# A change to a kernel

A Trainium2 kernel in raw Bass for eight cores. Each change is traced through the code before it is run; then its result is given, and at the end why.

## The inputs

From the reference program:

~~~python
kernel_name = 'mk_seq_preln_d4_jaxref_r8_8fc7a2'
~~~

The reference program's inputs, by name, type and shape, before any split over the cores:

~~~text
L0_attn_x: float32 [4, 512, 128]
L0_attn_g1: float32 [128]
L0_attn_b1: float32 [128]
L0_attn_Wqkv_a: float32 [128, 384]
L0_attn_bqkv_a: float32 [384]
L0_attn_Wp_a: float32 [128, 128]
L0_attn_bp_a: float32 [128]
L0_attn_Wqkv_s: float32 [128, 384]
L0_attn_bqkv_s: float32 [384]
L0_attn_Wo_s: float32 [128, 128]
L0_attn_bo_s: float32 [128]
L0_attn_Wo: float32 [128, 128]
L0_attn_bo: float32 [128]
L0_attn_gm: float32 [128]
L0_attn_bm: float32 [128]
L0_attn_W1: float32 [128, 512]
L0_attn_b1m: float32 [512]
L0_attn_W2: float32 [512, 128]
L0_attn_b2m: float32 [128]
L0_ffn_gate_w: float32 [8, 128]
L0_ffn_experts_gate_up: float32 [8, 352, 128]
L0_ffn_experts_down: float32 [8, 128, 176]
L0_ffn_shared_gate_w: float32 [352, 128]
L0_ffn_shared_up_w: float32 [352, 128]
L0_ffn_shared_down_w: float32 [128, 352]
L0_ffn_shared_expert_gate_w: float32 [1, 128]
L1_attn_ln_g: float32 [128]
L1_attn_ln_b: float32 [128]
L1_attn_qkv_w: float32 [384, 128]
L1_attn_qkv_b: float32 [384]
L1_attn_gate_w: float32 [128, 128]
L1_attn_gate_b: float32 [128]
L1_attn_proj_w: float32 [128, 128]
L1_attn_proj_b: float32 [128]
L1_ffn_gate_w: float32 [16, 128]
L1_ffn_gate_bias: float32 [16]
L1_ffn_Wg: float32 [16, 64, 128]
L1_ffn_Wu: float32 [16, 64, 128]
L1_ffn_Wd: float32 [16, 128, 64]
L1_ffn_Ws_g: float32 [128, 128]
L1_ffn_Ws_u: float32 [128, 128]
L1_ffn_Ws_d: float32 [128, 128]
L2_attn_ln_w: float32 [128]
L2_attn_ln_b: float32 [128]
L2_attn_Wi: float32 [64, 128]
L2_attn_bi: float32 [64]
L2_attn_Wf: float32 [64, 128]
L2_attn_bf: float32 [64]
L2_attn_Wz: float32 [64, 128]
L2_attn_bz: float32 [64]
L2_attn_Wo: float32 [64, 128]
L2_attn_bo: float32 [64]
L2_attn_Wp: float32 [128, 64]
L2_attn_bp: float32 [128]
L2_ffn_W_fc: float32 [512, 128]
L2_ffn_W_proj: float32 [128, 512]
L3_attn_wq: float32 [128, 128]
L3_attn_bq: float32 [128]
L3_attn_wk: float32 [128, 128]
L3_attn_bk: float32 [128]
L3_attn_wv: float32 [128, 128]
L3_attn_bv: float32 [128]
L3_attn_wo: float32 [128, 128]
L3_attn_bo: float32 [128]
L3_ffn_router_w: float32 [128, 8]
L3_ffn_router_b: float32 [8]
L3_ffn_w1: float32 [8, 128, 512]
L3_ffn_b1: float32 [8, 512]
L3_ffn_gate: float32 [8, 512]
L3_ffn_w2: float32 [8, 512, 128]
L3_ffn_b2: float32 [8, 128]
L3_ffn_sw1: float32 [128, 256]
L3_ffn_sb1: float32 [256]
L3_ffn_sgate: float32 [256]
L3_ffn_sw2: float32 [256, 128]
L3_ffn_sb2: float32 [128]
L3_ffn_shared_weight: float32 []
L3_ffn_ln_g: float32 [128]
L3_ffn_ln_b: float32 [128]
~~~

## The kernel

This version passes the check below. Parts that the changes do not touch are left out, as marked.

~~~python
from contextlib import ExitStack
import numpy as np
import concourse.bass as bass
from concourse import mybir
F32 = mybir.dt.float32
BF16 = mybir.dt.bfloat16
ALU = mybir.AluOpType
ACT = mybir.ActivationFunctionType
AX = mybir.AxisListType
P = 128
B, L, D, H = 4, 512, 128, 16
CORES = 8
# ... lines 13 to 15 left out
HALVES = 2
TPH = NT // HALVES
HALF = L // HALVES
OWN = L // CORES_PER_SEQ
OWN_TILES = OWN // P
VW = 32
GROUPS = H // 4
SCALE = float(E) ** -0.5
NEG = -1e30
# ... lines 25 to 30 stand in the diff
def stacked_rows(g):
    first = 64 * (g // 4) + g % 4
    return slice(first, first + 4 * E, 4)
MOE = {"L0": dict(blocks=14, experts=8, table=9, topk=2),
       "L1": dict(blocks=9, experts=16, table=17, topk=4),
       "L3": dict(blocks=34, experts=8, table=9, topk=2)}
# ... lines 37 to 40 left out
class Wall:
    def __init__(self):
        self.at, self.parts, self.n = {}, [], 0
    def put(self, name, array):
# ... lines 45 to 48 left out
        self.parts.append(array)
        self.n += array.shape[1]
    def array(self, rows, dtype):
        out = np.zeros((rows, self.n), dtype)
        for (at, n, r), a in zip(self.at.values(), self.parts):
# ... lines 54 to 59 left out
def constants():
    f = Wall()
    f.put("ident", np.eye(P, dtype=np.float32))
    r, c = np.arange(P)[:, None], np.arange(P)[None, :]
    f.put("causal", (r <= c).astype(np.float32))
    block = np.repeat(r // E == np.arange(H)[None, :], VW, 1).astype(np.float32)
    f.put("block", block)
    f.put("one_of_four", (r % 32 // E == np.arange(4)[None, :]).astype(np.float32))
    pick = np.zeros((2, P, 4 * E), np.float32)
# ... lines 69 to 77 left out
    below = (np.arange(4)[None, :] < np.arange(4)[:, None]).astype(np.float32)
# ... lines 79 to 86 left out
    nothing = np.full((P, P), NEG)
# ... lines 88 to 208 left out
    for core in range(CORES):
# ... lines 210 to 222 left out
def program(nc, T, at, shapes):
    with ExitStack() as ctx:
        def sb(name, shape, dt=F32):
            return ctx.enter_context(nc.sbuf_tensor(name, shape, dt))
# ... lines 227 to 232 left out
        def S(name):
            if name in ONCE:
                return ONCE[name]
            if name not in phase["sems"]:
                phase["sems"][name] = phase["open"].enter_context(nc.semaphore(name.replace(".", "_")))
            return phase["sems"][name]
# ... lines 239 to 241 left out
        def end_phase(last=False):
# ... lines 243 to 246 left out
            numbers = sorted(x.num for x in phase["sems"].values())
# ... lines 248 to 250 left out
        PS = ctx.enter_context(nc.psum_tensor("PS", [P, 8, 512], F32))
# ... lines 252 to 258 left out
        NTT = sb("NTT", [P, L])
        T0 = sb("T0", [P, L])
        T1 = sb("T1", [P, L])
        T2 = sb("T2", [P, L])
        T3 = sb("T3", [P, L])
# ... lines 264 to 272 left out
        PR = sb("PR", [P, 8, 512])
        SM = PR[:, 4:6, :]
        N_WALL = {n: shapes["w" + n][1] for n in ("L0", "L1", "L2", "L3")}
        WALL = {n: sb("wall_" + n, [P, N_WALL[n]]) for n in ("L0", "L1", "L3")}
        assert N_WALL["L2"] <= N_WALL["L0"]
        WALL["L2"] = WALL["L0"][:, 0:N_WALL["L2"]]
        N_INTO, N_DOWN = ({n: shapes[kind + n][1] for n in MOE} for kind in ("in", "down"))
        EARLY = sb("EARLY", [P, N_INTO["L0"] + N_DOWN["L0"]])
        assert N_DOWN["L3"] <= N_INTO["L0"] + N_DOWN["L0"]
        INTO = {"L0": EARLY[:, 0:N_INTO["L0"]], "L1": sb("into_L1", [P, N_INTO["L1"]]),
                "L3": sb("into_L3", [P, N_INTO["L3"]])}
        DOWN = {"L0": EARLY[:, N_INTO["L0"]:], "L1": sb("down_L1", [P, N_DOWN["L1"]]), "L3": EARLY[:, 0:N_DOWN["L3"]]}
        HOT = {n: sb("hot_" + n, list(shapes["hot" + n]), BF16) for n in MOE}
        CF = sb("CF", [P, shapes["cf"][1]])
        CB = sb("CB", [P, shapes["cb"][1]], BF16)
        ROWS = sb("ROWS", [1, shapes["rows"][1]])
        CT = sb("CT", [51, L], BF16)
        C32 = sb("C32", [9, OWN])
        GM = sb("GM", [P, NT])
# ... lines 292 to 297 stand in the diff
        MP = sb("MP", [P, 2, 3 * 8], BF16)
        MR = sb("MR", [3 * 8, P], BF16)
        CW = sb("CW", [P, NT, 17])
        CWR = sb("CWR", [P, NT, 17])
        CP = sb("CP", [P, NT * 3 * 17], BF16)
        b1g = sb("b1g", [P, MOE["L3"]["blocks"]])
        vec = sb("vec", [P, 4])
# ... lines 305 to 313 left out
        def w(layer, name, a=0, b=None):
            o, n, r = at[layer][name]
            return WALL[layer][0:r, o + a:o + (n if b is None else b)]
# ... lines 317 to 319 left out
        def cb(name):
            o, n, r = at["cb"][name]
            return CB[:, o:o + n]
# ... lines 323 to 327 left out
        def half(h):
            return slice(HALF * h, HALF * (h + 1))
# ... lines 330 to 333 left out
        def hbank(i):
            return PS[:, i, 0:HALF]
# ... lines 336 to 340 left out
        NORMS = {
# ... lines 342 to 363 left out
        def wait_norm(eng, k, n):
            eng.wait_ge(S("norm_in"), TURNED_AT[k] + n)
        def vector_norm(v, k, link, before=None):
            src, nt, _ = NORMS[k]
            for hf in range(HALVES):
                if before:
                    before(hf)
                for t in half_tiles(nt, hf):
                    v.bn_stats(stats[:, t, :], src[:, t, :]).then_inc(S("norm_stats"), 1)
                v.wait_ge(S("norm_stats"), TILES_AT[k] + nt // HALVES * (hf + 1))
                for t in half_tiles(nt, hf):
                    v.bn_aggr(moments[:, t, :], stats[:, t, :]).then_inc(S("norm_moments"), 1)
                v.wait_ge(S("norm_moments"), TILES_AT[k] + nt // HALVES * (hf + 1))
                ts = slice(nt // HALVES * hf, nt // HALVES * (hf + 1))
                for which in RSTDS[k]:
                    if which == "first":
                        i = v.tensor_scalar(small[:, 0, ts], moments[:, ts, 1], EPS, None, ALU.add)
                    else:
                        i = v.tensor_scalar(small[:, 4, ts], moments[:, ts, 1], 1.0 + EPS, EPS * EPS, ALU.mult, ALU.add)
                    i.then_inc(S("norm_var"), 1)
            for pos, which in enumerate(RSTDS[k]):
                dst = A2 if which == "second" else tok(T1) if k == "n0m" else A
                rstd = 5 if which == "second" else 1
                for hf in range(HALVES):
                    v.wait_ge(S("norm_rstd"), RSTD_AT[k] + len(RSTDS[k]) * hf + pos + 1)
                    for t in half_tiles(nt, hf):
                        v.tensor_scalar(dst[:, t, :], src[:, t, :], moments[:, t, 0:1], small[:, rstd, t:t + 1],
                                        ALU.subtract, ALU.mult).then_inc(S(k + "_" + which), 1)
        def gpsimd_norm(g, k):
            nt, n = NORMS[k][1], len(RSTDS[k])
            for hf in range(HALVES):
                ts = slice(nt // HALVES * hf, nt // HALVES * (hf + 1))
                g.wait_ge(S("norm_var"), RSTD_AT[k] + n * (hf + 1))
                if n == 1:
                    var, factor = (0, 1) if RSTDS[k] == ("first",) else (4, 5)
                    i = g.tensor_tensor(small[:, factor, ts], small[:, var, ts], small[:, 7, ts], ALU.pow)
                else:
# ... lines 401 to 408 stand in the diff
                pe.matmul(bank(b), cb("ident"), cb("mask_k"), start=True, stop=True, skip_group_check=True)
        def tensor_norm(pe, k, between=None):
            _, nt, results = NORMS[k]
            if k in WARM:
                keep_warm(pe, k, {"n3": 3, "n2": 7}.get(k, 6))
            if between:
                between()
            for s, (src, _, affine) in enumerate(results):
                for hf in range(HALVES):
                    pe.wait_ge(S(k + ("_second" if src is A2 else "_first")), nt // HALVES * (hf + 1))
                    for i, t in enumerate(half_tiles(nt, hf)):
                        last = pe.transpose(PS[:, 2 * s + hf, tile(i)], src[:, t, :], cf("ident"))
                    last.then_inc(S("norm_turned"), 1)
                    if hf == 0 and k in ("n0f", "n1f", "n2f", "n3"):
                        keep_warm(pe, "between", 3 if k == "n3" else 6)
        def scalar_ready(link, fn):
            link(link.eng.activation(vec[:, 1:2], small[:, 7, 0:1], fn))
        def scalar_norm(act, k):
            _, nt, results = NORMS[k]
            for s, (_, dst, affine) in enumerate(results):
                for hf in range(HALVES):
# ... lines 430 to 432 left out
                    if affine is None:
                        i = act.activation(dst[:, cols], turned, ACT.Copy)
                    else:
                        i = act.activation(dst[:, cols], turned, ACT.Identity, bias=affine[1], scale=affine[0])
                    i.then_inc(S("norm_in"), 1)
        LAYER = {"a": "L0", "s": "L0", "l": "L1", "f": "L3"}
        FROM = {"a": "n0", "s": "n0", "l": "n1", "f": "n3"}
# ... lines 440 to 446 left out
        def tensor_values(pe, a, hf):
            if a == "s":
                pe.wait_ge(S("a.v_in"), hf + 1)
            pe.matmul(hbank(4 + hf), row("ones"), row_by(a + "_bv", TPH), start=True, stop=True,
                      skip_group_check=True)
# ... lines 452 to 455 left out
        def tensor_qkv(pe, a):
# ... lines 457 to 464 left out
            if a == "l":
                for hf in range(HALVES):
                    wait_norm(pe, "n1", hf + 1)
# ... lines 468 to 517 left out
        def scalar_qk(act, a):
# ... lines 519 to 524 left out
            def made(hf):
                for i in makes(a, hf):
                    n = count(a, hf, i)
                    dst, e, src = (T0, T1)[i][:, half(hf)], (T2, T3)[i][:, half(hf)], hbank(2 * i + hf)
                    bias = w(lay, a + ("_bq", "_bk")[i])
                    if a == "l":
                        act.wait_ge(S("l.z"), n)
                        act.activation(e, dst, ACT.Exp).then_inc(S("l.e"), 1)
                        act.wait_ge(S("l.e"), n)
                        act.activation(dst, dst, ACT.Relu).then_inc(S("l.relu"), 1)
# ... lines 535 to 538 left out
            def made_s(i):
                act.wait_ge(S("a.p2"), both("a", 1))
                act.wait_ge(S("s.qk"), i + 1)
                if i == 0:
                    act.wait_ge(S("s.bias"), 1)
                bias, scale = (vec[:, 2:3], SCALE) if i == 0 else (w(lay, "s_bk"), 1.0)
# ... lines 545 to 583 left out
        def third_parts(eng, a, hf):
            for i in makes(a, hf):
                eng.wait_ge(S(a + ".p1"), count(a, hf, i))
                eng.tensor_tensor(parts_of(a, i, 2)[:, half(hf)], (T2, T3)[i][:, half(hf)],
                                  parts_of(a, i, 1)[:, half(hf)], ALU.subtract).then_inc(S(a + ".p2"), 1)
        def gpsimd_parts(g, chain, step):
            def elu(hf, i):
# ... lines 591 to 594 left out
                g.tensor_tensor(dst, e, dst, ALU.add).then_inc(S("s.f"), 1)
# ... lines 596 to 605 left out
        def vector_qk(v, a, link):
            lay = LAYER[a]
            if a == "s":
                v.tensor_scalar(vec[:, 2:3], w("L0", "s_bq"), SCALE, None, ALU.mult).then_inc(S("s.bias"), 1)
            if a == "f":
                wait_norm(v, "n3", 2)
                link(v.tensor_scalar(QN[:, :], NTT[:, half(0)], OWN_IN[:, 0:1], None, ALU.mult))
                v.scalar_tensor_tensor(out=QN[:, :], in0=NTT[:, half(1)], scalar=OWN_IN[:, 1:2], in1=QN[:, :],
                                       op0=ALU.mult, op1=ALU.add).then_inc(S("f.own"), 1)
            def gated(hf):
# ... lines 616 to 621 left out
                for i, (dst, bias) in enumerate(((T0, "_bq"), (T1, "_bk"))):
                    v.wait_ge(S("l.qk"), count(a, hf, i))
                    v.scalar_tensor_tensor(out=dst[:, hs], in0=hbank(2 * i + hf), scalar=w(lay, a + bias),
                                           in1=T3[:, hs], op0=ALU.add, op1=ALU.mult).then_inc(S("l.z"), 1)
            def elu(hf):
                hs = half(hf)
                for i, dst in enumerate((T0, T1)):
                    v.wait_ge(S(a + ".relu"), count(a, hf, i))
                    v.scalar_tensor_tensor(out=dst[:, hs], in0=(T2, T3)[i][:, hs], scalar=1.0, in1=dst[:, hs],
                                           op0=ALU.min, op1=ALU.add).then_inc(S(a + ".f"), 1)
# ... lines 632 to 655 left out
        def stack(eng, a, by, stages=range(4)):
            if a == "a" and by != "ACT":
                eng.wait_ge(S("zero_a"), 2)
            for stage, g in ISSUED[a][by]:
# ... lines 660 to 671 left out
                eng.dma_start(to, parts).then_inc(S(a + f".stacked{hf}{part}_{by}"), 16)
        def wait_stacked(eng, a, stage):
            hf, part = STAGES[a][stage]
            for by, issued in ISSUED[a].items():
                n = sum(of == stage for of, _ in issued)
                if n:
                    eng.wait_ge(S(a + f".stacked{hf}{part}_{by}"), 16 * n)
        STEPS, UNITS = 8, 4
# ... lines 680 to 682 left out
        LEAD, TURN = {"a": 10, "f": 11}, {"a": 3, "f": 2}
# ... lines 684 to 689 left out
        def score_1(pe, a, n):
# ... lines 691 to 695 left out
            if a == "a":
                lo = 1 if t == 0 else 0
                for j in range(2):
                    h = first + 2 * u + j
                    last = pe.matmul(PS[:, b, 256 * j + 128 * lo:256 * (j + 1)], QS[a][:, h, tile(t)],
                                     KS[a][:, h, P * (t - 1 + lo):P * (t + 1)], start=True, stop=True,
                                     skip_group_check=True)
# ... lines 703 to 705 left out
            last.then_inc(S(a + ".s1"), 1)
        def max_1(v, a, n):
# ... lines 708 to 710 left out
            v.wait_ge(S(a + ".s1"), n + 1)
# ... lines 712 to 725 left out
        def gpsimd_max(g, a, chain):
            n = HEADS[a]
            for step in range(STEPS):
# ... lines 729 to 736 left out
                g.tensor_tensor(out[2], left, out[1], ALU.subtract).then_inc(S(a + ".m_parts"), 1)
# ... lines 738 to 746 left out
        def copy_max(act, a, step):
# ... lines 748 to 751 left out
            act.activation(MR[0:r, :], bank(7).bitcast(BF16)[0:r, 0:P], ACT.Copy).then_inc(S(a + ".m_rows"), 1)
# ... lines 753 to 758 left out
        def score_2(pe, a, n):
# ... lines 760 to 766 left out
            if a == "a":
                pe.matmul(bank(b), cb("ident"), cb("mask_k0" if t == 0 else "mask_k"), start=True, stop=True,
                          skip_group_check=True)
# ... lines 770 to 781 left out
        def exp_2(act, a, n):
# ... lines 783 to 785 left out
            act.activation(PR[:, n % 8, :], bank(3 + n % 2), ACT.Exp, scale=SCALE).then_inc(S(a + ".exp"), 1)
# ... lines 787 to 818 left out
        def steps(a):
            for s in range(-LEAD[a], ALL_UNITS):
                one = s + LEAD[a]
                turn = one // UNITS - 1 if one % UNITS == TURN[a] and one >= UNITS and one // UNITS <= STEPS else None
                if a == "a" and one // UNITS == 1:
                    turn = 0 if one == UNITS else None
# ... lines 825 to 901 left out
                last = pe.transpose(k_turned(a, hf)[:, tile(t)], T1[:, tile(TPH * hf + t)], cf("ident"))
# ... lines 903 to 910 left out
        def tensor_linear_products(pe, a, i):
# ... lines 912 to 920 left out
            if i == 2 and a == "s":
                pe.wait_ge(S("a.ot"), 2)
# ... lines 923 to 926 left out
        def tensor_linear_start(pe, a):
# ... lines 928 to 931 left out
            if a == "s":
                tensor_turn_k(pe, a, 1)
                pe.wait_ge(S("a.ot"), 1)
            for i in range(GROUPS):
                tensor_linear_products(pe, a, i)
        def tensor_linear(pe, a):
# ... lines 938 to 963 left out
            for n in range(NT):
                if a == "s" and n == 1:
                    pe.wait_ge(S("a.ot"), 3)
# ... lines 967 to 981 left out
        def tensor_proj(pe, hf):
            wait_ot(pe, "a", hf)
            pe.matmul(PS[:, 6, half(hf)], w("L0", "Wp_a"), OT[:, half(hf)], start=True, stop=True
                      ).then_inc(S("a.proj"), 1)
        def vector_k_turned(v, a, hf):
            v.wait_ge(S(a + ".k_turned"), hf + 1)
            v.tensor_copy(T2[:, half(hf)], k_turned(a, hf)).then_inc(S(a + ".k_in"), 1)
# ... lines 989 to 1026 left out
        def scalar_linear(act, a):
            def raw(n):
# ... lines 1029 to 1034 left out
                act.activation(RAW, bank(PRODUCTS[i % 4]), ACT.Copy).then_inc(S(a + ".raw"), 1)
            raw(0)
            for n in range(NT):
                act.wait_ge(S(a + ".pv"), GROUPS * (n + 1))
                act.activation(BIG[:, :, tile(n)], bank(2 + n % 2).rearrange("p (g q) -> p g q", g=GROUPS),
                               ACT.Identity, bias=cf("eps_" + a)).then_inc(S(a + ".out"), 1)
                if n < NT - 1:
                    raw(n + 1)
                if a == "s" and n == 0:
                    act.wait_ge(S("a.proj"), HALVES)
                    act.activation(flat(A2), bank(6), ACT.Identity, bias=w("L0", "bp_a")).then_inc(S("a.sum"), 1)
# ... lines 1046 to 1049 left out
        def wait_ot(eng, a, hf):
            eng.wait_ge(S(a + ".ot"), {"a": (1, 3), "f": (1, 2), "s": (2, 4), "l": (2, 4)}[a][hf])
# ... lines 1052 to 1060 left out
        def tensor_gather(pe, a, step):
            first, n = GATHERS[a][step][2:]
            pe.wait_ge(S(a + ".out"), GROUPS * (first + n) if a == "f" else first + n)
            if a in LINEAR:
# ... lines 1065 to 1068 left out
                else:
                    pe.wait_ge(S(a + ".ot"), step)
# ... lines 1071 to 1082 left out
        def vector_gather(v, a, step, link):
# ... lines 1084 to 1087 left out
            v.tensor_tensor(OT[:, cols], gathered(a, step)[0], inverse, ALU.mult
                            ).then_inc(S(a + ".ot"), 1)
        def tensor_bias(pe, bias, hf, nt=NT):
            per = nt // HALVES
            pe.matmul(PS[:, 4 + hf, 0:P * per], row("ones"), row_by(bias, per), start=True, stop=True,
                      skip_group_check=True)
        def tensor_back(pe, name, bias, lhs, rhs, depth=1, ready=None, nt=NT, late=(), early=False):
# ... lines 1095 to 1099 left out
            for hf in range(HALVES):
# ... lines 1101 to 1104 left out
                for t in range(per):
                    for k in range(depth):
                        last = pe.matmul(PS[:, 4 + hf, tile(t)], lhs(k, per * hf + t), rhs(k),
                                         start=(not bias and t == 0 and k == 0), stop=True,
                                         skip_group_check=True)
                last.then_inc(S(name), 1)
        def vector_back(v, name, dst, other, link, hf, nt=NT):
# ... lines 1112 to 1140 left out
        def copy_weights(act, m, b):
            t3, n = 3 * MOE[m]["table"], P * TILES[m]
            act.wait_ge(S(m + ".ct_turned"), 1)
            act.activation(CT[0:t3, 0:n], bank(b).bitcast(BF16)[0:t3, 0:n], ACT.Copy).then_inc(S(m + ".ct_in"), 1)
# ... lines 1145 to 1225 left out
        def add_y(pe, m, hf):
            pe.wait_ge(S(m + ".y"), hf + 1)
            for i, t in enumerate(half_tiles(NT, hf)):
                last = pe.matmul(PS[:, TOKEN_BANKS[hf], tile(i)], T0[:, tile(t)], cf("ident"), start=False, stop=True,
                                 skip_group_check=True)
# ... lines 1231 to 1268 left out
        def scalar_copy_y(act, m):
            act.wait_ge(S(m + ".down"), PAIRS - 1 if m == "L3" else MOE[m]["blocks"] - BY_TOKEN)
            for hf in range(HALVES):
                cols = half_of(TILES[m], hf)
                act.activation(T0[:, cols], bank(Y_BANK)[:, cols], ACT.Copy).then_inc(S(m + ".y"), 1)
# ... lines 1274 to 1283 left out
        def tensor_experts_3(pe):
            t3, E1 = 3 * MOE["L3"]["table"], MOE["L3"]["table"]
            tensor_router(pe, "L3")
# ... lines 1287 to 1293 left out
                    last = pe.matmul(PS[:, FRONT[p % 4], OWN * i:OWN * (i + 1)], INTO["L3"][:, tile(2 * p + i)],
                                     AT[:, 0:OWN], start=True, stop=True, skip_group_check=True)
# ... lines 1296 to 1299 left out
                pe.matmul(PS[:, 3 + e % 2, 0:OWN], HOT["L3"][:, tile(e)], CT[0:t3, 0:OWN], start=True, stop=True
                          ).then_inc(S("L3.weights"), 1)
# ... lines 1302 to 1304 left out
                    last = pe.matmul(PS[:, Y_BANK, 0:OWN], DOWN["L3"][:, tile(2 * p + i)],
                                     PR[:, 4 + p % 4, OWN * i:OWN * (i + 1)], start=False,
                                     stop=(p == PAIRS - 2 and i == 1))
                last.then_inc(S("L3.down"), 1)
            def last_down(t):
# ... lines 1310 to 1313 left out
                              DOWN["L3"][:, tile(2 * p + i)], start=(i == 0), stop=True, skip_group_check=True)
                pe.wait_ge(S("L3.y"), t + 1)
                pe.matmul(PS[:, 4 + t, 0:D], T0[:, tile(t)], cf("ident"), start=False, stop=True,
                          skip_group_check=True).then_inc(S("L3.y_turned"), 1)
# ... lines 1318 to 1321 left out
                last = pe.transpose(PS[0:E1, 5, tile(t)], CW[:, t, 0:E1], cf("ident"))
# ... lines 1323 to 1338 left out
        def scalar_experts_3(act):
# ... lines 1340 to 1354 left out
            act.activation(C32[0:E1, :], PS[0:E1, 5, 0:OWN], ACT.Copy).then_inc(S("L3.c_in"), 1)
# ... lines 1356 to 1369 left out
        def vector_last_norm(v):
# ... lines 1371 to 1381 left out
            for t in range(OWN_TILES):
                v.wait_ge(S("y_rstd"), t + 1)
                v.wait_ge(S("y_scaled"), t + 1)
                v.scalar_tensor_tensor(out=OUT[:, t, :], in0=scaled[:, t, :], scalar=small[:, 1, t:t + 1],
                                       in1=XO[:, t, :], op0=ALU.mult, op1=ALU.add).then_inc(S("x_final"), 1)
        def rank_of(v, link, s, n, k, before, out, scratch, scratch2, halfway):
            G = s.shape[1]
# ... lines 1389 to 1392 left out
            s1 = scratch[:, 0:G * n * n].rearrange("p (g i j) -> p g i j", g=G, i=n)
# ... lines 1394 to 1402 left out
        def top_of(v, link, s, n, k, out, nt, halfway, at_end):
            top = T2[:, 0:8 * nt].rearrange("p (t e) -> p t e", t=nt)
            above, same, nth = (T2[:, 128 * i:128 * i + nt * n].rearrange("p (t e) -> p t e", t=nt)
# ... lines 1406 to 1425 left out
        def vector_route(v, m, link):
# ... lines 1427 to 1439 left out
            if m == "L1":
# ... lines 1441 to 1447 left out
                high = T1[:, 64:64 + 2 * gr].rearrange("p (g c) -> p g c", c=2)
                low = T1[:, 96:96 + 2 * gr].rearrange("p (g c) -> p g c", c=2)
# ... lines 1450 to 1469 left out
                link(v.tensor_reduce(r1, sel, AX.X, ALU.add))
                link(v.tensor_scalar(r1, r1, 1e-20, None, ALU.add))
# ... lines 1472 to 1477 left out
            else:
                link(v.tensor_reduce(r1, lg[:, :, 0:8], AX.X, ALU.max))
                v.tensor_tensor(tmp, lg[:, :, 0:8], by_row(r1), ALU.subtract).then_inc(S(m + ".lg"), 1)
                v.wait_ge(S(m + ".sg"), 1)
                link(v.tensor_reduce(r1, sc, AX.X, ALU.add))
                link(v.reciprocal(r1, r1))
                link(v.tensor_tensor(sc, sc, by_row(r1), ALU.mult))
                if m == "L0":
                    v.wait_ge(S("L0.sw"), 1)
                    v.tensor_scalar(small[:, 6, :], small[:, 6, :], 1.0, None, ALU.add)
# ... lines 1488 to 1492 left out
                if m == "L0":
                    v.tensor_tensor(CW[:, :, 0:8], sel, sc, ALU.mult)
                    link(v.reciprocal(CW[:, :, 8], small[:, 6, :]))
                else:
                    link(v.tensor_tensor(sel, sel, sc, ALU.mult))
                    link(v.tensor_reduce(r1, sel, AX.X, ALU.add))
                    link(v.reciprocal(r1, r1))
                    link(v.tensor_tensor(CW[:, 0:nt, 0:8], sel, by_row(r1), ALU.mult))
                    v.wait_ge(S("L3.sw"), 1)
                    link(v.tensor_copy(CW[:, 0:nt, 8], vec[:, 0:1].to_broadcast([P, nt])))
# ... lines 1503 to 1505 left out
            link(v.tensor_tensor(left, cw, cp[:, :, 0, :], ALU.subtract))
            link(v.tensor_copy(cp[:, :, 1, :], left))
            v.tensor_tensor(cp[:, :, 2, :], left, cp[:, :, 1, :], ALU.subtract).then_inc(S(m + ".cp"), 1)
        def scalar_route(act, m):
            lg, sc, _, tmp = route_views(m)
            act.wait_ge(S(m + ".lg"), 1)
            act.activation(sc, tmp, ACT.Sigmoid if m == "L1" else ACT.Exp).then_inc(S(m + ".sg"), 1)
# ... lines 1513 to 1519 stand in the diff
        STABLE = big[0:N, 0:L + 1]
        Z_IN, Z_OUT = big[0:N, 2 * L:3 * L], big[0:N, 3 * L:4 * L]
        CELL, CELL_TANH = T0[0:N, :], T1[0:N, :]
        WALL_FIRST = at["L0"]["first"][0]
        CF_FIRST = at["cf"]["causal"][0]
        block = begin_phase()
        @block.sync
        def _(sp):
            sp.dma_start(flat(X), T["x"]).then_inc(S("x_in"), 16)
            sp.dma_start(WALL["L0"][:, 0:WALL_FIRST], T["wL0"][:, 0:WALL_FIRST]).then_inc(S("wall_L0_first"), 16)
            sp.dma_start(CB[:, :], T["cb"]).then_inc(S("cb_in"), 16)
# ... lines 1531 to 1542 left out
        def _(g):
# ... lines 1544 to 1551 left out
            g.memset(small[:, 7, :], -0.5).then_inc(S("half_ready"), 1)
# ... lines 1553 to 1574 left out
            g.wait_ge(S("norm_rstd"), RSTD_AT["n1"])
# ... lines 1576 to 1582 left out
            g.wait_ge(S("norm_rstd"), RSTD_AT["n1f"])
# ... lines 1584 to 1592 left out
            g.tensor_tensor(flat(X), flat(X), flat(A), ALU.add).then_inc(S("x_plus_norm"), 1)
        @block.scalar
        def _(act):
# ... lines 1596 to 1632 left out
        def _(v):
# ... lines 1634 to 1648 left out
            for hf in range(HALVES):
                v.wait_ge(S("a.sum"), 1)
                v.wait_ge(S("s.proj"), hf + 1)
# ... lines 1652 to 1670 left out
        def _(pe):
# ... lines 1672 to 1676 left out
            def mlp_bias():
                pe.wait_ge(S("norm_stats"), TILES_AT["n0m"] + TPH + 1)
# ... lines 1679 to 1689 left out
            for hf in range(HALVES):
                if hf:
                    for other in range(HALVES):
                        tensor_bias(pe, "bo", other)
                    keep_warm(pe, "s.ot", 0)
                wait_ot(pe, "s", hf)
                pe.matmul(hbank((1, 7)[hf]), w("L0", "Wo_s"), OT[:, half(hf)], start=True, stop=True
                          ).then_inc(S("s.proj"), 1)
            tensor_back(pe, "mixed", "bo", lambda k, t: flat(A2)[:, tile(t)], lambda k: w("L0", "Wo"),
                        ready=lambda hf: pe.wait_ge(S("s.sum"), hf + 1), early=True)
            tensor_norm(pe, "n0m", mlp_bias)
            for n in range(8):
                hf, m = divmod(n, 4)
                if n < 2:
                    wait_norm(pe, "n0m", n + 1)
                if n >= 4:
                    pe.wait_ge(S("mlp.gelu"), n - 3)
                pe.matmul(hbank(m), w("L0", "W1", P * m, P * (m + 1)), T2[:, half(hf)],
                          start=True, stop=True).then_inc(S("mlp.up"), 1)
            tensor_back(pe, "mlp.back", "b2m", lambda k, t: BIG[:, k, tile(t)],
                        lambda k: w("L0", "W2", P * k, P * (k + 1)), depth=4,
                        ready=lambda hf: pe.wait_ge(S("mlp.gelu"), 4 * (hf + 1)), early=True)
            tensor_norm(pe, "n0f")
            tensor_experts(pe, "L0")
            tensor_norm(pe, "n1")
# ... lines 1715 to 1717 left out
            tensor_back(pe, "l.back", "proj_b", lambda k, t: OT[:, tile(t)], lambda k: w("L1", "proj_w"),
                        ready=lambda hf: (hf and keep_warm(pe, "l.ot", 0), wait_ot(pe, "l", hf)), late=(1,))
            tensor_norm(pe, "n1f")
            tensor_experts(pe, "L1")
            for i, bias in enumerate(("bi", "bf")):
                pe.matmul(PS[0:N, GATE_BANKS[i], :], row(bias), row_by("ones", NT), start=True, stop=True,
                          skip_group_check=True)
            keep_warm(pe, "last", 7)
# ... lines 1726 to 1728 left out
        def _(sp):
            stack(sp, "f", "SP")
            sync_max(sp, "f")
            for t in range(OWN_TILES):
                sp.wait_ge(S("x_final"), t + 1)
                sp.dma_start(T["out"][:, tile(t)], OUT[:, t, :]).then_inc(S("out_done"), 16)
            sp.wait_ge(S("out_done"), 16 * OWN_TILES)
# ... lines 1736 to 1752 stand in the diff
            g.wait_ge(S("x_spiked"), HALVES)
            g.wait_ge(S("own_in"), 16)
            g.tensor_scalar(flat(XO), flat(X)[:, half(0)], OWN_IN[:, 0:1], None, ALU.mult).then_inc(S("own_parts"), 1)
            g.tensor_scalar(XS.rearrange("p t d -> p (t d)"), flat(X)[:, half(1)], OWN_IN[:, 1:2], None, ALU.mult).then_inc(S("own_parts"), 1)
            g.wait_ge(S("own_parts"), 2)
            g.tensor_tensor(flat(XO), flat(XO), XS.rearrange("p t d -> p (t d)"), ALU.add).then_inc(S("own_x"), 1)
            gpsimd_norm(g, "n3f")
            for t in range(OWN_TILES):
                g.wait_ge(S("y_moments"), t + 1)
                chain(g.tensor_scalar(small[:, 0, t:t + 1], moments[:, t, 1:2], EPS, None, ALU.add))
                g.tensor_tensor(small[:, 1, t:t + 1], small[:, 0, t:t + 1], small[:, 7, t:t + 1], ALU.pow
                                ).then_inc(S("y_rstd"), 1)
        @block.scalar
# ... lines 1766 to 1778 stand in the diff
            act.wait_ge(S("g.c"), 1)
            for hf in range(HALVES):
                act.activation(CELL_TANH[:, half(hf)], CELL[:, half(hf)], ACT.Tanh).then_inc(S("g.tanh"), 1)
            scalar_norm(act, "n2f")
            for n in range(8):
                act.wait_ge(S("spk.up"), n + 1)
# ... lines 1785 to 1802 stand in the diff
            scalar_softmax(act, "f")
            scalar_ready(link, ACT.Exp)
            scalar_norm(act, "n3f")
            scalar_route(act, "L3")
            scalar_experts_3(act)
        @block.vector
        def _(v):
            link = Link(v, S("vector_chain"))
            v.wait_ge(S("wall_L2"), 16)
            vector_norm(v, "n2", link)
            v.wait_ge(S("g.proj"), 1)
            v.tensor_scalar(LOG_IN, PS[0:N, GATE_BANKS[0], :], 20.0, -20.0, ALU.min, ALU.max).then_inc(S("g.log"), 1)
            v.wait_ge(S("g.proj"), 2)
            v.tensor_scalar(LOG_KEEP, PS[0:N, GATE_BANKS[1], :], 20.0, -20.0, ALU.min, ALU.max
                            ).then_inc(S("g.log"), 1)
            v.wait_ge(S("g.log"), 2)
            link(v.memset(STABLE[:, 0:1], 0.0))
            link(v.tensor_tensor_scan(STABLE[:, 1:L + 1], LOG_KEEP, LOG_IN, 0.0, ALU.add, ALU.max))
# ... lines 1821 to 1831 stand in the diff
                                ).then_inc(S("g.h"), 1)
            vector_norm(v, "n2f", link, lambda hf: vector_back(v, "g.back", X, X, link, hf))
            for n in range(8):
# ... lines 1835 to 1868 stand in the diff
            vector_norm(v, "n3f", link, lambda hf: (hf and vector_gather(v, "f", 1, link),
                                                    vector_back(v, "f.back", XO, XO, link, hf, OWN_TILES)))
            vector_route(v, "L3", link)
            link(v.tensor_tensor(XO[:, :, :], XO[:, :, :],
                                 w("L3", "ln_b3").unsqueeze(1).to_broadcast([P, OWN_TILES, D]), ALU.add))
            vector_experts_3(v)
            vector_last_norm(v)
# ... lines 1876 to 1884 stand in the diff
            keep_warm(pe, "g.back", 2)
            tensor_back(pe, "g.back", "bp", lambda k, t: OT[0:N, tile(t)], lambda k: w("L2", "Wp"),
                        ready=lambda hf: pe.wait_ge(S("g.h"), hf + 1), early=True)
            tensor_norm(pe, "n2f")
            for n in range(8):
                hf, m = divmod(n, 4)
                if n < 2:
                    wait_norm(pe, "n2f", n + 1)
                if n >= 4:
                    pe.wait_ge(S("spk.h"), n - 3)
                pe.matmul(hbank(n % 4), w("L2", "W_fc", P * m, P * (m + 1)), AT[:, half(hf)],
                          start=True, stop=True).then_inc(S("spk.up"), 1)
# ... lines 1897 to 1907 stand in the diff
            def last_tile(hf):
                if hf:
                    tensor_gather(pe, "f", 1)
                    keep_warm(pe, "f.ot", 7)
                wait_ot(pe, "f", hf)
            pe.wait_ge(S("f.out"), ALL_UNITS // UNITS - 1)
            for hf in range(HALVES):
                tensor_bias(pe, "bo3", hf, OWN_TILES)
            tensor_back(pe, "f.back", "bo3", lambda k, t: OT[:, tile(t)], lambda k: w("L3", "wo"),
                        ready=last_tile, nt=OWN_TILES, early=True)
            tensor_norm(pe, "n3f")
            tensor_experts_3(pe)
        end_phase(last=True)
# ... lines 1921 to 1934 left out
~~~

## The check

Each version is built for the chip and then run in the instruction-level simulator with its race detector on. The run must end, and the outputs must be finite and agree with the reference within bounds. A version can fail by a data race, a semaphore race, a deadlock, NaN or inf, wrong values, a read of memory that it has not written, or a refusal by the build. The simulator fills memory that was never written with NaN and refuses most reads of bytes that still belong to an earlier tile. The race detector takes semaphore waits and drains, with what follows from them, as order. Queue order serves between TensorE's matmuls and transposes, except in the row-tile case below; on another engine it does not order a compute instruction's write after an earlier compute instruction's read, whatever the distance. It also counts as data races, when nothing orders them, two engines on one PSUM bank and 32-partition quadrant, reads included; two matmuls from different row tiles of one tiling mode into one bank and quadrant; and two Pool instructions in which different Q7 cores both read or both write the same 16 partitions, the cores being counted from each operand's start partition. A wait on an engine's compute instruction covers its earlier compute instructions. Most reads of SBUF or PSUM bytes last written under another tensor's name are refused, padding included.

## Change 1, to the kernel above

~~~diff
--- before.py
+++ after.py
@@ -25,6 +25,27 @@
 EPS = 1e-5
 SPIKE_STEPS = 5
 LINEAR_EPS = {"s": 1e-6, "l": 1e-5}
+def spike_levels(decay=float(np.float32(0.9)), threshold=1.0):
+    pieces = []
+    def walk(low, high, gain, lost, step, fired, last):
+        if step == SPIKE_STEPS:
+            pieces.append((low, fired))
+            return
+        gain, lost = decay * gain + 1.0, decay * lost + last * threshold
+        edge = (threshold + lost) / gain
+        if low < edge:
+            walk(low, min(edge, high), gain, lost, step + 1, fired, 0)
+        if edge < high:
+            walk(max(edge, low), high, gain, lost, step + 1, fired + 1, 1)
+    walk(float("-inf"), float("inf"), 0.0, 0.0, 0, 0, 0)
+    found = []
+    for (_, below), (edge, above) in zip(pieces, pieces[1:]):
+        if above != below:
+            level = np.float32(edge)
+            if float(level) > edge:
+                level = np.nextafter(level, np.float32(-np.inf))
+            found.append((float(level), above - below))
+    return found
 Q_PARTS = (0, 0, 1, 1, 0, 2)
 K_PARTS = (0, 1, 0, 1, 2, 0)
 M_ROW = 96
@@ -292,6 +313,8 @@
         stats = sb("stats", [P, NT, 6])
         moments = sb("moments", [P, NT, 2])
         small = sb("small", [P, 8, NT])
+        half_bias = sb("half_bias", [64, 1])
+        level_bias = sb("level_bias", [P, 2])
         MASKED = sb("MASKED", [P, 2, 512], BF16)
         MX = sb("MX", [P, 2, 8])
         MXR = sb("MXR", [P, 2, 8])
@@ -401,8 +424,8 @@
                     i = g.tensor_tensor(small[:, 1:6:4, ts], small[:, 0:5:4, ts],
                                         small[:, 7, ts].unsqueeze(1).to_broadcast([P, 2, nt // HALVES]), ALU.pow)
                 i.then_inc(S("norm_rstd"), n)
-        WARM = {"x": 8, "n0m": 7, "n0f": 9, "n1": 13, "n1f": 10, "n2": 9, "last": 6, "tail": 4, "between": 2, "f.lead": 2, "n2f": 12, "n3": 12, "n3f": 5, "a.s1": 4, "f.s1": 20,
-                "lead": 1, "s.ot": 4, "l.ot": 4, "f.ot": 6, "l.turn": 8, "g.back": 22, "spk": 2,
+        WARM = {"x": 8, "n0m": 7, "n0f": 9, "n1": 13, "n1f": 10, "n2": 9, "last": 6, "tail": 4, "between": 2, "f.lead": 2, "n2f": 12, "n3": 9, "n3f": 5, "a.s1": 4, "f.s1": 20,
+                "lead": 1, "s.ot": 4, "l.ot": 4, "f.ot": 6, "l.turn": 8, "g.back": 22, "spk": 1,
                 "L3.ct": 1, "L3.weights": 3}
         def keep_warm(pe, what, b):
             for _ in range(WARM[what]):
@@ -1513,7 +1536,11 @@
             if m == "L0":
                 act.activation(small[:, 6, :], lg[:, :, 8], ACT.Exp, scale=-1.0).then_inc(S("L0.sw"), 1)
         def SPIKES(n):
-            return PR[:, 6 + n % 2, :].bitcast(BF16)[:, HALF * (n // 2 % 2):HALF * (n // 2 % 2 + 1)]
+            return PR[:, 5 + n // 4, :].bitcast(BF16)[:, HALF * (n % 4):HALF * (n % 4 + 1)]
+        LEVELS = sorted(spike_levels(), key=lambda level: level[1] == 1)
+        ON_ACT = 2
+        ON_DVE = len(LEVELS) - ON_ACT
+        assert ON_DVE == 3 and all(weight == 1 for _, weight in LEVELS[ON_DVE:])
         N = 64
         GATE_BANKS = (3, 6, 7, 0)
         LOG_IN, LOG_KEEP, IN_GATE, KEEP_GATE = (t[0:N, :] for t in (T0, T1, T2, T3))
@@ -1736,17 +1763,18 @@
         @block.gpsimd
         def _(g):
             chain = Link(g, S("gpsimd_chain"))
+            for i in range(ON_ACT):
+                g.memset(level_bias[:, i:i + 1], -LEVELS[ON_DVE + i][0]).then_inc(S("spk.levels"), 1)
+            g.wait_ge(S("wall_L2"), 16)
+            g.tensor_scalar(half_bias[:, :], w("L2", "bo"), 0.5, None, ALU.mult).then_inc(S("g.half_bias"), 1)
             gpsimd_norm(g, "n2")
+            g.wait_ge(S("L3.sw_tanh"), 1)
+            g.tensor_scalar(vec[:, 0:1], vec[:, 0:1], 0.5, 0.5, ALU.mult, ALU.add).then_inc(S("L3.sw"), 1)
+            g.wait_ge(S("g.z"), 2)
+            g.tensor_scalar(Z_OUT, Z_OUT, 0.5, 0.5, ALU.mult, ALU.add).then_inc(S("g.z_out"), 1)
             gpsimd_norm(g, "n2f")
             g.wait_ge(S("wall_L3"), 16)
             g.tensor_tensor(b1g[:, :], w("L3", "b1"), w("L3", "gate"), ALU.mult).then_inc(S("L3.b1g"), 1)
-            for step in range(SPIKE_STEPS):
-                n = HALVES * step + 1
-                g.wait_ge(S("spk.step"), n + 1)
-                if step >= 2:
-                    g.wait_ge(S("spk.counted"), n - 3)
-                g.tensor_scalar(SPIKES(n), (T0, T1)[step % 2][:, half(1)], -1.0, None, ALU.is_lt
-                                ).then_inc(S("spk.spiked_too"), 1)
             gpsimd_norm(g, "n3")
             stack(g, "f", "POOL")
             gpsimd_max(g, "f", chain)
@@ -1766,13 +1794,16 @@
         def _(act):
             link = Link(act, S("scalar_chain"))
             act.wait_ge(S("wall_L2"), 16)
-            scalar_ready(link, ACT.Sigmoid)
+            scalar_ready(link, ACT.Exp)
             scalar_norm(act, "n2")
             act.wait_ge(S("wall_L3"), 16)
-            act.activation(vec[:, 0:1], w("L3", "shared_w"), ACT.Sigmoid).then_inc(S("L3.sw"), 1)
+            act.activation(vec[:, 0:1], w("L3", "shared_w"), ACT.Tanh, scale=0.5).then_inc(S("L3.sw_tanh"), 1)
+            act.wait_ge(S("g.proj"), 3)
+            act.activation(Z_IN, PS[0:N, GATE_BANKS[2], :], ACT.Tanh, bias=w("L2", "bz")).then_inc(S("g.z"), 1)
             act.wait_ge(S("g.proj"), 4)
-            act.activation(Z_OUT, PS[0:N, GATE_BANKS[3], :], ACT.Sigmoid, bias=w("L2", "bo")).then_inc(S("g.z"), 1)
-            act.activation(Z_IN, PS[0:N, GATE_BANKS[2], :], ACT.Tanh, bias=w("L2", "bz")).then_inc(S("g.z"), 1)
+            act.wait_ge(S("g.half_bias"), 1)
+            act.activation(Z_OUT, PS[0:N, GATE_BANKS[3], :], ACT.Tanh, bias=half_bias[:, :], scale=0.5
+                           ).then_inc(S("g.z"), 1)
             for i in range(2):
                 act.wait_ge(S("g.arg"), i + 1)
                 act.activation((IN_GATE, KEEP_GATE)[i], (IN_GATE, KEEP_GATE)[i], ACT.Exp).then_inc(S("g.exp"), 1)
@@ -1785,18 +1816,17 @@
                 if n >= 4:
                     act.wait_ge(S("spk.h"), n - 3)
                 act.activation(PR[:, n % 4, 0:HALF], hbank(n % 4), ACT.Relu).then_inc(S("spk.relu"), 1)
-            for step in range(SPIKE_STEPS):
-                n = HALVES * step
-                sign = PR[:, 4 + step % 2, 0:HALF]
-                act.wait_ge(S("spk.step"), n + 1)
-                if step >= 2:
-                    act.wait_ge(S("spk.spiked"), step - 1)
-                act.activation(sign, (T0, T1)[step % 2][:, half(0)], ACT.Sign, scale=-0.5,
-                               bias=small[:, 7, 0:1]).then_inc(S("spk.sign"), 1)
-                act.wait_ge(S("spk.sign"), step + 1)
-                if step >= 2:
-                    act.wait_ge(S("spk.counted"), n - 3)
-                act.activation(SPIKES(n), sign, ACT.Relu).then_inc(S("spk.spiked"), 1)
+            act.wait_ge(S("spk.levels"), ON_ACT)
+            for hf in range(HALVES):
+                act.wait_ge(S("spk.back"), hf + 1)
+                signs = [PR[:, 4 - hf, half(i)] for i in range(ON_ACT)]
+                for i in range(ON_ACT):
+                    act.activation(signs[i], hbank(4 + hf), ACT.Sign, bias=level_bias[:, i:i + 1]
+                                   ).then_inc(S("spk.sign"), 1)
+                for i in range(ON_ACT):
+                    act.wait_ge(S("spk.sign"), ON_ACT * hf + i + 1)
+                    act.activation(SPIKES(len(LEVELS) * hf + ON_DVE + i), signs[i], ACT.Relu
+                                   ).then_inc(S("spk.spiked_too"), 1)
             act.wait_ge(S("wall_L3"), 16)
             scalar_norm(act, "n3")
             scalar_qk(act, "f")
@@ -1821,11 +1851,12 @@
             v.tensor_tensor(IN_GATE, LOG_IN, STABLE[:, 1:L + 1], ALU.subtract).then_inc(S("g.arg"), 1)
             link(v.tensor_tensor(LOG_KEEP, LOG_KEEP, STABLE[:, 0:L], ALU.add))
             v.tensor_tensor(KEEP_GATE, LOG_KEEP, STABLE[:, 1:L + 1], ALU.subtract).then_inc(S("g.arg"), 1)
-            v.wait_ge(S("g.z"), 2)
+            v.wait_ge(S("g.z"), 1)
             v.wait_ge(S("g.exp"), 1)
             link(v.tensor_tensor(IN_GATE, IN_GATE, Z_IN, ALU.mult))
             v.wait_ge(S("g.exp"), 2)
             v.tensor_tensor_scan(CELL, KEEP_GATE, IN_GATE, 0.0, ALU.mult, ALU.add).then_inc(S("g.c"), 1)
+            v.wait_ge(S("g.z_out"), 1)
             for hf in range(HALVES):
                 v.wait_ge(S("g.tanh"), hf + 1)
                 v.tensor_tensor(OT[0:N, half(hf)], Z_OUT[:, half(hf)], CELL_TANH[:, half(hf)], ALU.mult
@@ -1835,34 +1866,25 @@
                 v.wait_ge(S("spk.relu"), n + 1)
                 v.scalar_tensor_tensor(out=BIG[:, n % 4, half(n // 4)], in0=hbank(n % 4), scalar=0.0,
                                        in1=PR[:, n % 4, 0:HALF], op0=ALU.max, op1=ALU.mult).then_inc(S("spk.h"), 1)
-            def membrane(hf, step):
-                return (T0, T1)[step % 2][:, half(hf)]
-            for hf in range(HALVES):
+            def above(hf, levels):
                 v.wait_ge(S("spk.back"), hf + 1)
-                v.tensor_scalar(membrane(hf, 0), hbank(4 + hf), -1.0, None, ALU.mult).then_inc(S("spk.step"), 1)
-            for step in range(1, SPIKE_STEPS):
-                for hf in range(HALVES):
-                    v.wait_ge(S("spk.step"), HALVES * (step - 1) + hf + 1)
-                    v.scalar_tensor_tensor(out=T3[:, half(hf)], in0=membrane(hf, step - 1), scalar=0.9,
-                                           in1=hbank(4 + hf), op0=ALU.mult, op1=ALU.subtract
-                                           ).then_inc(S("spk.decay"), 1)
-                for hf in range(HALVES):
-                    v.wait_ge(S("spk.decay"), HALVES * (step - 1) + hf + 1)
-                    if step >= 2:
-                        v.wait_ge(S(("spk.sign", "spk.spiked_too")[hf]), step - 1)
-                    v.scalar_tensor_tensor(out=membrane(hf, step), in0=membrane(hf, step - 1), scalar=-1.0,
-                                           in1=T3[:, half(hf)], op0=ALU.is_lt, op1=ALU.add
-                                           ).then_inc(S("spk.step"), 1)
+                for i in levels:
+                    level, weight = LEVELS[i]
+                    v.tensor_scalar(SPIKES(len(LEVELS) * hf + i), hbank(4 + hf), level, float(weight), ALU.is_gt, ALU.mult
+                                    ).then_inc(S("spk.spiked"), 1)
             def spikes(hf):
-                v.wait_ge(S("spk.counted"), HALVES * (SPIKE_STEPS - 1) + hf + 1)
+                v.wait_ge(S("spk.counted"), hf + 1)
                 ts = slice(TPH * hf, TPH * (hf + 1))
                 v.scalar_tensor_tensor(out=X[:, ts, :], in0=hbank(6 + hf).rearrange("p (t d) -> p t d", t=TPH),
                                        scalar=1.0 / SPIKE_STEPS, in1=X[:, ts, :], op0=ALU.mult, op1=ALU.add
                                        ).then_inc(S("x_spiked"), 1)
                 v.wait_ge(S("x_spiked"), hf + 1)
+            above(0, range(ON_DVE))
+            above(1, range(ON_DVE))
+            spikes(0)
             v.wait_ge(S("wall_L3"), 16)
             v.wait_ge(S("own_in"), 16)
-            vector_norm(v, "n3", link, spikes)
+            vector_norm(v, "n3", link, lambda hf: hf and spikes(1))
             vector_qk(v, "f", link)
             vector_softmax(v, "f", link)
             v.wait_ge(S("own_x"), 1)
@@ -1876,9 +1898,14 @@
         @block.tensor
         def _(pe):
             tensor_norm(pe, "n2")
-            wait_norm(pe, "n2", 2)
-            for i, m in enumerate(("Wi", "Wf", "Wz", "Wo")):
-                pe.matmul(PS[0:N, GATE_BANKS[i], :], w("L2", m), NTT[:, :], start=(i >= 2), stop=True,
+            for i, m in enumerate(("Wi", "Wf")):
+                for hf in range(HALVES):
+                    wait_norm(pe, "n2", hf + 1)
+                    last = pe.matmul(PS[0:N, GATE_BANKS[i], half(hf)], w("L2", m), NTT[:, half(hf)], start=False,
+                                     stop=True, skip_group_check=True)
+                last.then_inc(S("g.proj"), 1)
+            for i, m in ((2, "Wz"), (3, "Wo")):
+                pe.matmul(PS[0:N, GATE_BANKS[i], :], w("L2", m), NTT[:, :], start=True, stop=True,
                           skip_group_check=True).then_inc(S("g.proj"), 1)
             for hf in range(HALVES):
                 tensor_bias(pe, "bp", hf)
@@ -1897,11 +1924,17 @@
             tensor_back(pe, "spk.back", None, lambda k, t: BIG[:, k, tile(t)],
                         lambda k: w("L2", "W_proj", P * k, P * (k + 1)), depth=4,
                         ready=lambda hf: pe.wait_ge(S("spk.h"), 4 * (hf + 1)))
-            for n in range(HALVES * SPIKE_STEPS):
-                keep_warm(pe, "spk", 3)
-                pe.wait_ge(S(("spk.spiked", "spk.spiked_too")[n % HALVES]), n // HALVES + 1)
-                pe.matmul(hbank(6 + n % HALVES), cb("ident"), SPIKES(n), start=(n < HALVES), stop=True,
-                          skip_group_check=True).then_inc(S("spk.counted"), 1)
+            for hf in range(HALVES):
+                for i in range(len(LEVELS)):
+                    if hf:
+                        keep_warm(pe, "spk", 3)
+                    if i < ON_DVE:
+                        pe.wait_ge(S("spk.spiked"), ON_DVE * hf + i + 1)
+                    else:
+                        pe.wait_ge(S("spk.spiked_too"), ON_ACT * hf + i - ON_DVE + 1)
+                    last = pe.matmul(hbank(6 + hf), cb("ident"), SPIKES(len(LEVELS) * hf + i), start=(i == 0), stop=True,
+                                     skip_group_check=True)
+                last.then_inc(S("spk.counted"), 1)
             tensor_norm(pe, "n3")
             tensor_qkv(pe, "f")
             tensor_softmax(pe, "f")
~~~

### Trace

1. Hunks in the diff's order.
 - `spike_levels` is added: a build-time walk that returns (threshold, weight) pairs.
 - SBUF tensors `half_bias` [64, 1] and `level_bias` [P, 2] are added.
 - `WARM["n3"]` goes 12 to 9, `WARM["spk"]` 2 to 1.
 - `SPIKES(n)` moves to `PR` slots 5 to 7. `LEVELS`, `ON_ACT` = 2 and `ON_DVE` are added.
 - GpSimd writes `level_bias`, `half_bias`, `vec[:, 0:1]` and `Z_OUT`. Its five spike steps go. Semaphores are `spk.levels`, `g.half_bias`, `L3.sw`, `g.z_out`.
 - ScalarE replaces Sigmoid by Tanh, makes `Z_IN` before `Z_OUT`, and its spike loop now reads `hbank(4 + hf)`.
 - VectorE waits `g.z` 1 and later `g.z_out`. The membrane recurrence becomes `above(hf, levels)`, which reads `hbank(4 + hf)`.
 - TensorE splits the Wi and Wf products by half, and sums 5 spike maps per half into banks 6 and 7.

2. Do the thresholds reproduce the recurrence? The removed code held m = -v, with `T3` = 0.9m - x and then (m < -1) + T3, so v' = 0.9v + x - spike. The walk keeps v = gain*x - lost, with gains 1, 1.9, 2.71, 3.439, 4.0951. With no spike before it, the last edge is 1/4.0951 = 0.244, count 0 to 1. After a spike at step 2 and none at step 3, lost is 0.9 and the edge is 1.9/4.0951 = 0.464, count 1 to 2. Then 2.81/4.0951 = 0.686 (2 to 3) and 3.71/4.0951 = 0.906 (3 to 4). With four spikes, lost is 3.439 and the edge is 4.439/4.0951 = 1.084 (4 to 5). The edges between these, such as 0.5263, 0.738 and 1.0, keep the same count on both sides. There are five levels, each of weight 1, so `assert ON_DVE == 3 and all(...)` holds.

3. Are the edges rounded the right way? `nextafter(level, -inf)` gives the largest float32 not above the edge, so x > level equals x > edge. Sign(x - level) followed by Relu gives 1 above and 0 otherwise. Values agree apart from inputs within rounding of an edge.

4. Slots: n runs 0 to 9. n = 0 gives `PR` 5, columns 0:256 in bf16; n = 5 gives slot 6, 256:512; n = 9 gives slot 7, 256:512. All ten are disjoint. The signs lie in `PR[:, 4]` for hf 0 and `PR[:, 3]` for hf 1. Slot 3 held the relu output that VectorE reads for `spk.h` 8. The hf 1 sign waits `spk.back` 2, which follows PE's wait on `spk.h` 8. Closed.

5. Sigmoid as tanh: 0.5 + 0.5*tanh(z/2). `Z_OUT` uses scale 0.5 and bias `half_bias` = 0.5*bo, after `act.wait_ge(S("g.half_bias"), 1)`. GpSimd rescales it in place after `g.z` 2, and VectorE reads it after `g.z_out` 1. `vec[:, 0:1]` is rescaled after `L3.sw_tanh`, and its reader waits `L3.sw`. Every GpSimd operand here is SBUF, so the ban on PSUM is respected. The row range of `w("L2", "bo")` depends on the wall, whose lines are left out, but the bias was already used on 64 rows.

6. `g.z`: both increments come from ScalarE, `Z_IN` first. `v.wait_ge(S("g.z"), 1)` before the product with `Z_IN` needs exactly that first one. Ordered.

7. Can the gate section stop? GpSimd waits `wall_L2`, then runs norm n2, then waits `L3.sw_tanh`. ScalarE issues that after `scalar_norm(act, "n2")`, which needs only the n2 norm. `g.z` 2 needs `g.proj` 4 from PE, and PE needs nothing from GpSimd past n2. GpSimd then reaches n2f while VectorE waits `g.z_out` before its n2f norm. There is no cycle.

8. Gate products: banks 3 and 6 get the bias from the phase before with `start=True`, so both halves accumulate with `start=False`. The first half waits `norm_in` for half 0, and the increment sits on the second half's matmul. The n2 transposes are in banks 0 and 1. Bank 0 is written by Wo only after the wait for half 1. Closed.

9. Spike counts on PE: for hf 0 the waits are `spk.spiked` 1, 2, 3 and `spk.spiked_too` 1, 2. For hf 1 they are 4, 5, 6 and 3, 4. VectorE gives 3 per half and ScalarE 2 per half, so totals 6 and 4 match. The first matmul of each half has `start=True` in its own bank. `keep_warm` writes bank 3, whose last reader is covered by `spk.h` 8. The `spk.counted` waits drop to hf + 1, one increment per half. No deadlock.

10. Which engines now read bank 4 + hf? VectorE: `v.wait_ge(S("spk.back"), hf + 1)`, then three `tensor_scalar` with `hbank(4 + hf)` as input, all 128 partitions. ScalarE: `act.wait_ge(S("spk.back"), hf + 1)`, then two `activation(signs[i], hbank(4 + hf), ACT.Sign, ...)`, also all 128 partitions. Before the change ScalarE read `(T0, T1)[...]` in SBUF, so only VectorE touched these banks here.

11. Does anything order the two? For hf 0, PE increments `spk.back` to 1 and both engines are released. ScalarE's other wait, `spk.levels` 2, comes from GpSimd memsets at the start of the phase and says nothing of VectorE. `above(0, ...)` follows VectorE's `spk.h` 8 in its queue, and ScalarE does not wait for that at hf 0. For hf 1, `spk.back` 2 releases ScalarE, whose own work for hf 0 comes first, while VectorE runs `above(0)` and `above(1)` with no wait on `spk.sign` or `spk.spiked_too`. VectorE waits on no ScalarE increment after `spk.relu` 8, and ScalarE waits on no `spk.spiked`. So reads of bank 4 and of bank 5 by two engines are unordered. The Trainium skill's PSUM page counts ScalarE read against VectorE read on one bank and quadrant as a collision, and the check counts reads too. The earlier relu path did order such a pair, through `v.wait_ge(S("spk.relu"), n + 1)`.

12. Could timing alone separate them? For bank 4 ScalarE may be well ahead, since VectorE still finishes its h products. For bank 5 both are released around the same `spk.back` increment. Order is taken from semaphores and drains, and neither stands between them.

13. Remaining places: `spikes(0)` reads bank 6 after `spk.counted` 1 while PE goes on in banks 7 and 3. The n3 norm takes `spikes(1)` only for hf 1, and `X` half 0 is ready by the wait on `x_spiked` inside `spikes(0)`. Nothing wrong.

14. The arithmetic, counts and waits hold up. The fault expected first is the unordered pair of ScalarE Sign and VectorE `is_gt` reads on PSUM bank 4, and again on bank 5. No wait in the printed lines closes it on any schedule. The forecast is a data race report.

Verdict before the run: it fails with a data race (chance of passing: 8 in 100).

### Result

The version failed with a data race.

~~~text
PsumBankConflict: PSUM bank conflict (core 0): Activation READ(PS) and the earlier DVE READ(PS) both use PSUM bank 4, partitions 0-31, and nothing orders them: the earlier instruction is DVE instruction #473 and engine Activation is only synchronized with DVE instructions through #466.
Prior Instruction I-3404 : DVE TensorScalarPtr out=[dt.bfloat16@PR_set+5632:[[8192, 128], [1, 256]]] in=[dt.float32@PS_set+2048:[[4096, 128], [1, 256]], 0.686185896396637, 1] op0=AluOpType.is_gt reverse0=False op1=AluOpType.mult reverse1=False apply_transpose=False is_tensor_scalar_addr=False is_scalar_tensor_tensor=False is_tensor_tensor_scan=False negate_second_output=False  update:S[spk_spiked]++1
Current Instruction I-3050 : ACT Activation wait:S[spk_back]>=1 out=[dt.float32@PR_set+2048:[[4096, 128], [1, 256]]] in=[dt.float32@PS_set+2048:[[4096, 128], [1, 256]], dt.float32@level_bias_set:[[2, 128], [1, 1]], 1, 0] func=ActivationFunctionType.Sign  update:S[spk_sign]++1
~~~

## Trying a fix

Step 11 found it: `I-3404`, the `0.686` `is_gt` of `above(0, ...)`, is DVE #473, and Activation `I-3050`, the hf 0 Sign, is synchronized only through #466. Bank 5 has the same gap. VectorE must wait for each half's `ON_ACT` signs; ScalarE already runs them independently.

~~~diff
--- before.py
+++ after.py
@@ -1868,4 +1868,5 @@
                                        in1=PR[:, n % 4, 0:HALF], op0=ALU.max, op1=ALU.mult).then_inc(S("spk.h"), 1)
             def above(hf, levels):
+                v.wait_ge(S("spk.sign"), ON_ACT * (hf + 1))
                 v.wait_ge(S("spk.back"), hf + 1)
                 for i in levels:
~~~

Waits for `spk.sign` 2 and 4 put both ScalarE reads of banks 4 and 5 before VectorE's three. The signs need only `spk.levels` and `spk.back`, whose last VectorE source is `spk.h` 8, queued before `above(0, ...)`, so no cycle appears. All `spk.sign` counts come from ScalarE in order, four in total. Later TensorE work already waits for `spk.spiked` 6 and `spk.spiked_too` 4. The remaining risk is a second fault in a left-out line. Chance of passing: 88 in 100.

The patched version passed the check.

The pass confirms that the waits for `spk.sign` 2 and 4 order the two engines' reads of banks 4 and 5 in the simulator; the patched version was not run on a chip. The patch cures the fault and keeps all of the change. It gives up the overlap of a half's three compares with its two Signs. ScalarE could instead wait for `spk.spiked` 3 and 6 before its Signs.

## Why change 1 failed

The deciding rule is that two engines on one PSUM bank and 32-partition quadrant must be ordered, reads included. The check states it, and so does the Trainium skill's PSUM page. Before the change VectorE alone read banks 4 and 5 at this place; ScalarE read `(T0, T1)` in SBUF.

A chip would be exposed too: the page measured ScalarE read against VectorE read raising `PSUM_COLLISION`, with mostly wrong read data where the streams overlap.

The trace in hindsight. Step 11 decided it, and step 10 supplied what the change had altered. Step 11's "VectorE waits on no ScalarE increment after `spk.relu` 8" holds for the compares; later code waits on `L3.sg`.

The failing run does not settle the gate, tanh and level arithmetic. The patched version leaves all of that code as it was and passes, so steps 2, 3 and 5 to 9 are borne out in the simulator within the check's bounds. Step 5 left the rows of `bo` to omitted lines.

To carry over. When a change gives a second engine its own access to a PSUM bank and 32-partition quadrant that another engine also uses, look for an order between the two accesses, direct or through other waits, even when both are reads. A shared wait on the producing matmul orders neither against the other.
